# A change to a kernel

A Trainium2 kernel in raw Bass. Each change is traced through the code before it is run; then its result is given, and at the end why.

## The inputs

From the reference program:

~~~python
kernel_name = 'mk_dlrm_tower_d1_rec_r8_6635b7'
~~~

The reference program's inputs, by name, type and shape:

~~~text
r_dense_x: float32 [2048, 128]
ids: int32 [2048, 26]
tbl_0: float32 [125000, 128]
tbl_1: float32 [1000, 128]
tbl_2: float32 [12500, 128]
tbl_3: float32 [12500, 128]
tbl_4: float32 [12500, 128]
tbl_5: float32 [1000, 128]
tbl_6: float32 [12500, 128]
tbl_7: float32 [1250, 128]
tbl_8: float32 [1000, 128]
tbl_9: float32 [12500, 128]
tbl_10: float32 [1250, 128]
tbl_11: float32 [1250, 128]
tbl_12: float32 [1000, 128]
tbl_13: float32 [1000, 128]
tbl_14: float32 [1000, 128]
tbl_15: float32 [1250, 128]
tbl_16: float32 [12500, 128]
tbl_17: float32 [12500, 128]
tbl_18: float32 [12500, 128]
tbl_19: float32 [1250, 128]
tbl_20: float32 [1250, 128]
tbl_21: float32 [1000, 128]
tbl_22: float32 [1250, 128]
tbl_23: float32 [1250, 128]
tbl_24: float32 [1000, 128]
tbl_25: float32 [1000, 128]
W_top1: float32 [479, 512]
b_top1: float32 [512]
W_top2: float32 [512, 256]
b_top2: float32 [256]
W_top3: float32 [256, 1]
~~~

## The kernel

This version passes the check below. Lines that stand in the diff are not repeated here, as marked.

~~~python
from contextlib import ExitStack
import numpy as np
import concourse.bass as bass
from concourse import mybir
P = 128
B = 2048
D = 128
NF = 27
DENSE = 26
QUAD = 32
# ... lines 11 to 17 stand in the diff
COLUMN_OF = GATHERED + [DENSE] + ONEHOT
NG = len(GATHERED)
NO = len(ONEHOT)
# ... lines 21 to 34 stand in the diff
PITCH = NF + HALF
# ... lines 36 to 41 stand in the diff
ALU = mybir.AluOpType
ACT = mybir.ActivationFunctionType
def pair_order():
    return [(g, (g + k) % NF) for g in range(NF) for k in range(1, HALF + 1)]
def top1_row_order():
    first = {}
    for i in range(NF):
        for j in range(i + 1, NF):
            first[(i, j)] = len(first)
    rows = []
    for a, b in pair_order():
# ... lines 53 to 59 stand in the diff
        def psum(name, shape):
            return ctx.enter_context(nc.psum_tensor(name, shape, F32))
# ... lines 62 to 103 stand in the diff
        transposed = sem("transposed")
# ... lines 105 to 110 stand in the diff
        z1_turned = sem("z1_turned")
        z2_wrapped = sem("z2_wrapped")
        pairs_ready = sem("pairs_ready")
# ... lines 114 to 141 stand in the diff
                body(2 * i + 1, 1, False)
                body(2 * i + 2, 0, False)
            body(PAIRS - 1, (PAIRS - 1) % 2, True)
# ... lines 145 to 167 stand in the diff
            with nc.allow_non_contiguous_dma(reason="small vectors, one element per partition"):
# ... lines 169 to 192 stand in the diff
                                    pattern=[[-1, P]], channel_multiplier=1).then_inc(ident_ready, 1)
            def pair(p, par, last):
# ... lines 195 to 504 stand in the diff
        "b1": inputs["b_top1"],
        "w2": inputs["W_top2"],
        "b2": inputs["b_top2"],
        "w3": inputs["W_top3"],
    }
    for f in range(26):
        laid[f"tbl_{f}"] = inputs[f"tbl_{f}"]
    arrays, aps = {}, {}
    for name, a in laid.items():
        a = np.ascontiguousarray(a)
        arrays["in_" + name] = a
        aps[name] = nc.dram_tensor("in_" + name, a.shape, mybir.dt.from_np(a.dtype), kind="ExternalInput").ap()
    out = nc.dram_tensor("out_y", (B, 1), F32, kind="ExternalOutput").ap()
    tables = [aps.pop(f"tbl_{f}") for f in range(26)]
    build(nc, out=out, tables=tables, **aps)
    r = run(nc, [arrays], core_ids=[0])
    return r.results[0]["out_y"]
~~~

## The check

Each version is built for the chip and then run in the instruction-level simulator with its race detector on. The run must end, and the outputs must be finite and agree with the reference within bounds. A version can fail by a data race, a semaphore race, a deadlock, NaN or inf, wrong values, a read of memory that it has not written, or a refusal by the build. The simulator fills memory that was never written with NaN and refuses most reads of bytes that still belong to an earlier tile.

## Change 1, to the kernel above

~~~diff
--- before.py
+++ after.py
@@ -11,7 +11,7 @@
 SPG = P // QUAD
 GROUPS = P // SPG
 TILES = B // P
-PAIRS = B // (2 * P)
+PAIRS = TILES // 2
 S2 = 2 * P
 ONEHOT = [1, 5, 8, 12, 13, 14]
 GATHERED = [f for f in range(26) if f not in ONEHOT]
@@ -21,14 +21,11 @@
 OH_ROWS = 1000
 OH_K = 8
 OH_P = OH_ROWS // OH_K
-OH_FILLS = NO // 2
-RING = 2 * OH_K
 TCH = 4
-T_FILLS = (NG + 1 + TCH - 1) // TCH
-FRONT = 2 * T_FILLS + OH_FILLS
-GCHUNKS = 4
-CG = GROUPS // GCHUNKS
-BACK = 6
+TF = (NG + TCH - 1) // TCH
+GC = 4
+CG = GROUPS // GC
+BK = 4
 NPAIR = NF * (NF - 1) // 2
 HALF = (NF - 1) // 2
 TOP = NF - HALF
@@ -36,6 +33,7 @@
 ZK = 3
 ZP = NPAIR // ZK
 H1, H2 = 512, 256
+M1, M2 = H1 // P, H2 // P
 F32 = mybir.dt.float32
 F32R = mybir.dt.float32r
 I32 = mybir.dt.int32
@@ -53,7 +51,19 @@
         i, j = sorted((COLUMN_OF[a], COLUMN_OF[b]))
         rows.append(first[(i, j)])
     return rows + list(range(NPAIR, NPAIR + D))
-def build(nc, dense, ids, ids_t, w1, b1, w2, b2, w3, out, tables):
+def tile_steps(u, first, last):
+    tabs = [] if last else list(range(NO))[u * ((NO + 1) // 2):(u + 1) * ((NO + 1) // 2)]
+    o = [[("O", m)] for m in tabs] + [[]] * 4
+    mlp = not (first and u == 0)
+    z, l1, l2, l3 = ([("Z", 0)], [("L", 1)], [("L", 2)], [("L", 3)]) if mlp else ([], [], [], [])
+    t = [[("T", c)] for c in range(TF)]
+    g = [[("G", c)] for c in range(GC)]
+    if last and u == 1:
+        order = [t[0], t[1], z, t[2], l1, t[3], l2, l3] + t[4:] + g
+    else:
+        order = [t[0], t[1], o[0], t[2], t[3], o[1], z] + t[4:] + [l1, o[2], l2, o[3], g[0], g[1], l3, g[2], g[3]]
+    return [step for part in order for step in part]
+def build(nc, dense_t, ids, ids_t, w1, b1, w2, b2, w3, out, tables):
     with ExitStack() as ctx:
         def sb(name, shape, dt=F32):
             return ctx.enter_context(nc.sbuf_tensor(name, shape, dt))
@@ -62,42 +72,43 @@
         def sem(name):
             return ctx.enter_context(nc.semaphore(name))
         ct = sb("ct", [P, 4, GROUPS, SPG, QUAD])
-        gat = sb("gat", [P, 2, NG + 1, D])
+        gat = sb("gat", [P, 2, NG, D])
         idx = sb("idx", [P, 2, 26], I32)
         idb = sb("idb", [P, NO, S2], I32)
         tab_hi = sb("tab_hi", [P, NO, OH_K, D], F32R)
         tab_lo = sb("tab_lo", [P, NO, OH_K, D], F32R)
-        ring = sb("ring", [P, RING, S2], F32R)
+        ring = sb("ring", [P, 2, OH_K, S2], F32R)
         rowid_i = sb("rowid_i", [P, OH_K], I32)
         rowid = sb("rowid", [P, OH_K])
         ident = sb("ident", [P, P])
         z1 = sb("z1", [P, GROUPS, NF])
         z2 = sb("z2", [P, NF, PITCH])
-        zc = sb("zc", [P, 2, NPAIR])
-        zt = sb("zt", [P, 2, ZK, S2])
-        dt = sb("dt", [P, 2, S2])
+        zc = sb("zc", [P, NPAIR])
+        zt = sb("zt", [P, ZK, P])
+        dt = sb("dt", [P, 4, P])
         w1z = sb("w1z", [P, ZK, H1])
         w1d = sb("w1d", [P, H1])
-        w2s = sb("w2s", [P, H1 // P, H2])
-        w3s = sb("w3s", [P, H2 // P])
-        b1s = sb("b1s", [P, H1 // P])
-        b2s = sb("b2s", [P, H2 // P])
-        h1 = sb("h1", [P, H1 // P, S2])
-        h2 = sb("h2", [P, H2 // P, S2])
-        yrow = sb("yrow", [1, 2, S2])
-        front = psum("front", [P, 2, 512])
+        w2s = sb("w2s", [P, M1, H2])
+        w3s = sb("w3s", [P, M2])
+        b1s = sb("b1s", [P, M1])
+        b2s = sb("b2s", [P, M2])
+        h1 = sb("h1", [P, M1, P])
+        h2 = sb("h2", [P, M2, P])
+        yrow = sb("yrow", [1, P])
+        front = psum("front", [P, 2, TCH, P])
+        prod = psum("prod", [P, 512])
         gram = psum("gram", [P, 2, CG, P])
-        back = psum("back", [P, 2, 512])
+        back = psum("back", [P, 512])
         ids_in = [sem(f"ids_in{i}") for i in range(2)]
-        dense_in = [sem(f"dense_in{i}") for i in range(2)]
-        gathered = [sem(f"gathered{i}") for i in range(2)]
-        idb_in = [sem(f"idb_in{i}") for i in range(OH_FILLS)]
-        table_in = [sem(f"table_in{i}") for i in range(NO)]
+        dense_in = [sem(f"dense_in{i}") for i in range(4)]
+        gathered = [[sem(f"gathered{i}_{c}") for c in range(TF)] for i in range(2)]
+        idb_in = [sem(f"idb_in{m}") for m in range(NO)]
+        table_in = [sem(f"table_in{m}") for m in range(NO)]
         weights_in = sem("weights_in")
-        rowid_ready = sem("rowid_ready")
+        rowid_made = sem("rowid_made")
         ident_zeroed = sem("ident_zeroed")
         ident_ready = sem("ident_ready")
-        const_cast = sem("const_cast")
+        rowid_ready = sem("rowid_ready")
         pads_ready = sem("pads_ready")
         hi_ready = sem("hi_ready")
         lo_ready = sem("lo_ready")
@@ -105,6 +116,7 @@
         front_free = sem("front_free")
         built = sem("built")
         used = sem("used")
+        prod_free = sem("prod_free")
         gram_done = sem("gram_done")
         gram_act = sem("gram_act")
         gram_dve = sem("gram_dve")
@@ -114,28 +126,17 @@
         back_done = sem("back_done")
         back_free = sem("back_free")
         y_out = sem("y_out")
-        def front_index(p, k):
-            return OH_FILLS + FRONT * p + k
-        def back_index(p, k):
-            return 1 + BACK * (p - 1) + k
-        def front_bank(par, k):
-            return front_index(par, k) % 2
-        def back_bank(k):
-            return (1 + k) % 2
-        def raw_table(o):
+        def static(p, at_most):
+            return isinstance(p, int) and p <= at_most
+        def fill_columns(c):
+            return range(c * TCH, min((c + 1) * TCH, NG))
+        def front_bank(par, u, c):
+            return (TF * (2 * par + u) + c) % 2
+        def ring_half(par, m):
+            return (NO * par + m) % 2
+        def raw_table(m):
             flat = ct[:, 2:4, :, :, :].rearrange("p s g j f -> p (s g j f)")
-            return flat[0:OH_P, o * OH_K * D:(o + 1) * OH_K * D]
-        def front_fills(last_pair):
-            order = []
-            for u in range(2):
-                order += [("T", u, c) for c in range(T_FILLS)]
-            if last_pair:
-                return order
-            half = T_FILLS // 2
-            at = [half, T_FILLS, 2 * T_FILLS]
-            for n, a in enumerate(at[:OH_FILLS]):
-                order.insert(a + n, ("O", None, n))
-            return order
+            return flat[0:OH_P, m * OH_K * D:(m + 1) * OH_K * D]
         def run_pairs(eng, body):
             body(0, 0, False)
             with eng.Fori(0, (PAIRS - 2) // 2) as i:
@@ -145,23 +146,22 @@
         block = ctx.enter_context(nc.Block())
         @block.sync
         def _(sp):
-            def load_ids(t, slot):
-                sp.dma_start(idx[:, slot, :], ids[bass.ds(t * P, P), :]).then_inc(ids_in[slot], 16)
+            def load_ids(t, u):
+                sp.dma_start(idx[:, u, :], ids[bass.ds(t * P, P), :]).then_inc(ids_in[u], 16)
             def load_dense(t, slot):
-                sp.dma_start(gat[:, slot, NG, :], dense[bass.ds(t * P, P), :]).then_inc(dense_in[slot], 16)
-            def load_idb(p, n):
-                src = ids_t[2 * n:2 * n + 2, bass.ds(p * S2, S2)].unsqueeze(0).to_broadcast([P, 2, S2])
-                sp.dma_start(idb[:, 2 * n:2 * n + 2, :], src).then_inc(idb_in[n], 16)
-            for t in range(2):
-                load_ids(t, t)
-            load_idb(0, 0)
-            for o in range(NO):
-                sp.dma_start(raw_table(o), tables[ONEHOT[o]].rearrange("(p k) d -> p (k d)", k=OH_K)
-                             ).then_inc(table_in[o], 16)
-            for n in range(1, OH_FILLS):
-                load_idb(0, n)
-            for t in range(2):
-                load_dense(t, t)
+                sp.dma_start(dt[:, slot, :], dense_t[:, bass.ds(t * P, P)]).then_inc(dense_in[slot], 16)
+            def load_idb(p, m):
+                src = ids_t[m:m + 1, bass.ds(p * S2, S2)].unsqueeze(0).to_broadcast([P, 1, S2])
+                sp.dma_start(idb[:, m:m + 1, :], src).then_inc(idb_in[m], 16)
+            load_ids(0, 0)
+            for m in range(NO):
+                load_idb(0, m)
+                sp.dma_start(raw_table(m), tables[ONEHOT[m]].rearrange("(p k) d -> p (k d)", k=OH_K)
+                             ).then_inc(table_in[m], 16)
+                if m == 0:
+                    load_ids(1, 1)
+                    load_dense(0, 0)
+                    load_dense(1, 1)
             sp.dma_start(w1z[0:ZP, :, :], w1[0:NPAIR, :].rearrange("(k p) n -> p k n", p=ZP)).then_inc(weights_in, 16)
             sp.dma_start(w1d[:, :], w1[NPAIR:NPAIR + D, :]).then_inc(weights_in, 16)
             sp.dma_start(w2s[:, :, :], w2.rearrange("(k p) n -> p k n", p=P)).then_inc(weights_in, 16)
@@ -169,24 +169,21 @@
                 sp.dma_start(w3s[:, :], w3.rearrange("(k p) n -> p (k n)", p=P)).then_inc(weights_in, 16)
                 sp.dma_start(b1s[:, :], b1.rearrange("(k p) -> p k", p=P)).then_inc(weights_in, 16)
                 sp.dma_start(b2s[:, :], b2.rearrange("(k p) -> p k", p=P)).then_inc(weights_in, 16)
-            def next_idb(p, n):
-                sp.wait_ge(built, RING * (OH_FILLS * p + n + 1))
-                load_idb(p + 1, n)
             def pair(p, par, last):
                 for u in range(2):
                     t = 2 * p + u
-                    if not (isinstance(p, int) and p == 0):
-                        sp.wait_ge(gathered[u], 16 * NG * p)
+                    if not static(p, 0):
+                        sp.wait_ge(transposed, TF * (t - 1))
                         load_ids(t, u)
-                        sp.wait_ge(transposed, T_FILLS * (t - 1))
-                        load_dense(t, u)
-                    if not last:
-                        for n in ((0, 1) if u == 0 else range(2, OH_FILLS)):
-                            next_idb(p, n)
+                        load_dense(t, 2 * par + u)
+                    for kind, m in tile_steps(u, False, last):
+                        if kind == "O":
+                            sp.wait_ge(built, OH_K * (NO * p + m + 1))
+                            load_idb(p + 1, m)
             run_pairs(sp, pair)
         @block.gpsimd
         def _(pool):
-            nc.gpsimd.iota(rowid_i[:, :], pattern=[[1, OH_K]], base=0, channel_multiplier=OH_K).then_inc(rowid_ready, 1)
+            nc.gpsimd.iota(rowid_i[:, :], pattern=[[1, OH_K]], base=0, channel_multiplier=OH_K).then_inc(rowid_made, 1)
             nc.gpsimd.memset(ident[:, :], 0.0).then_inc(ident_zeroed, 1)
             pool.wait_ge(ident_zeroed, 1)
             nc.gpsimd.affine_select(out=ident[:, :], in_=ident[:, :], compare_op=ALU.not_equal, fill=1.0, base=0,
@@ -195,310 +192,243 @@
                 for u in range(2):
                     t = 2 * p + u
                     pool.wait_ge(ids_in[u], 16 * (p + 1))
-                    for i, f in enumerate(GATHERED):
-                        if i % TCH == 0 and not (isinstance(p, int) and p == 0):
-                            pool.wait_ge(transposed, T_FILLS * (t - 2) + i // TCH + 1)
-                        nc.gpsimd.indirect_dma_start(
-                            out=gat[:, u, i, :], out_offset=None, in_=tables[f][:, :],
-                            in_offset=bass.IndirectOffsetOnAxis(ap=idx[:, u, f:f + 1], axis=0),
-                        ).then_inc(gathered[u], 16)
+                    pool.nop(nofuse=True)
+                    for c in range(TF):
+                        if not static(p, 0):
+                            pool.wait_ge(transposed, TF * (t - 2) + c + 1)
+                            pool.nop(nofuse=True)
+                        for i in fill_columns(c):
+                            f = GATHERED[i]
+                            nc.gpsimd.indirect_dma_start(
+                                out=gat[:, u, i, :], out_offset=None, in_=tables[f][:, :],
+                                in_offset=bass.IndirectOffsetOnAxis(ap=idx[:, u, f:f + 1], axis=0),
+                            ).then_inc(gathered[u][c], 16)
             run_pairs(pool, pair)
         @block.tensor
         def _(pe):
-            def front_wait(p, k):
-                pe.wait_ge(front_free, front_index(p, k) - 1)
-            def transpose_fill(p, par, k, u, c):
-                front_wait(p, k)
-                bank = front_bank(par, k)
-                cols = range(c * TCH, min((c + 1) * TCH, NG + 1))
+            def transpose_fill(p, par, u, c):
+                t = 2 * p + u
+                pe.wait_ge(gathered[u][c], 16 * len(fill_columns(c)) * (p + 1))
+                if not (static(p, 0) and TF * t + c < 2):
+                    pe.wait_ge(front_free, TF * t + c - 1)
+                for n, col in enumerate(fill_columns(c)):
+                    ins = nc.tensor.transpose(front[:, front_bank(par, u, c), n, :], gat[:, u, col, :], ident[:, :])
+                ins.then_inc(transposed, 1)
+            def onehot_products(p, par, m):
+                n = NO * p + m
+                half = ring_half(par, m)
+                if not (static(p, 0) and m == 0):
+                    pe.wait_ge(prod_free, n)
+                for k in range(OH_K):
+                    pe.wait_ge(built, OH_K * n + k + 1)
+                    nc.tensor.matmul(prod[:, 0:S2], tab_hi[0:OH_P, m, k, :], ring[0:OH_P, half, k, :],
+                                     start=(k == 0), stop=False)
+                    nc.tensor.matmul(prod[:, 0:S2], tab_lo[0:OH_P, m, k, :], ring[0:OH_P, half, k, :],
+                                     start=False, stop=(k == OH_K - 1)).then_inc(used, 1)
+            def gram_chunk(p, par, u, c):
+                t = 2 * p + u
+                n = GC * t + c
                 if c == 0:
-                    pe.wait_ge(gathered[u], 16 * NG * (p + 1))
-                if NG in cols:
-                    pe.wait_ge(dense_in[u], 16 * (p + 1))
-                for n, col in enumerate(cols):
-                    ins = nc.tensor.transpose(front[:, bank, n * P:(n + 1) * P], gat[:, u, col, :], ident[:, :])
-                ins.then_inc(transposed, 1)
-            def onehot_fill(p, n, bank):
-                for a in range(2):
-                    for k in range(OH_K):
-                        m = a * OH_K + k
-                        pe.wait_ge(built, RING * (OH_FILLS * p + n) + m + 1)
-                        dst = front[:, bank, a * S2:(a + 1) * S2]
-                        nc.tensor.matmul(dst, tab_hi[0:OH_P, 2 * n + a, k, :], ring[0:OH_P, m, :],
-                                         start=(k == 0), stop=False)
-                        ins = nc.tensor.matmul(dst, tab_lo[0:OH_P, 2 * n + a, k, :], ring[0:OH_P, m, :],
-                                               start=False, stop=(k == OH_K - 1))
-                        ins.then_inc(used, 1)
-            def gram_tile(p, par, u, last):
+                    pe.wait_ge(front_free, TF * (t + 1))
+                if not (static(p, 0) and u == 0 and c < 2):
+                    pe.wait_ge(gram_act, n - 1)
+                    pe.wait_ge(gram_dve, n - 1)
+                for i in range(CG):
+                    four = ct[:, 2 * par + u, c * CG + i, :, :]
+                    ins = nc.tensor.matmul(gram[:, c % 2, i, 0:SPG * NF].rearrange("p (j f) -> p j f", j=SPG),
+                                           four.rearrange("p j f -> p (j f)"), four[:, :, 0:NF], start=True, stop=True)
+                ins.then_inc(gram_done, 1)
+            def transpose_pairs(t):
+                pe.wait_ge(pairs_ready, t + 1)
+                if not static(t, 0):
+                    pe.wait_ge(back_free, BK * t)
+                for k in range(ZK):
+                    ins = nc.tensor.transpose(back[0:ZP, k * P:(k + 1) * P], zc[:, k * ZP:(k + 1) * ZP], ident[:, :])
+                ins.then_inc(back_done, 1)
+            def layer(t, n, slot):
+                if n == 1 and static(t, 0):
+                    pe.wait_ge(weights_in, 16 * 6)
+                pe.wait_ge(back_free, BK * t + n)
+                if n == 1:
+                    for m in range(M1):
+                        dst, units = back[:, m * P:(m + 1) * P], slice(m * P, (m + 1) * P)
+                        nc.tensor.matmul(dst, w1d[:, units], dt[:, slot, :], start=True, stop=False)
+                        for k in range(ZK):
+                            ins = nc.tensor.matmul(dst, w1z[0:ZP, k, units], zt[0:ZP, k, :],
+                                                   start=False, stop=(k == ZK - 1))
+                elif n == 2:
+                    for m in range(M2):
+                        for k in range(M1):
+                            ins = nc.tensor.matmul(back[:, m * P:(m + 1) * P], w2s[:, k, m * P:(m + 1) * P], h1[:, k, :],
+                                                   start=(k == 0), stop=(k == M1 - 1))
+                else:
+                    for k in range(M2):
+                        ins = nc.tensor.matmul(back[0:1, 0:P], w3s[:, k:k + 1], h2[:, k, :],
+                                               start=(k == 0), stop=(k == M2 - 1))
+                ins.then_inc(back_done, 1)
+            for m in range(NO):
+                pe.wait_ge(hi_ready, m + 1)
+                pe.wait_ge(lo_ready, m + 1)
+                onehot_products(0, 0, m)
+            pe.wait_ge(ident_ready, 1)
+            pe.wait_ge(pads_ready, 2)
+            def pair(p, par, last):
+                for u in range(2):
+                    t = 2 * p + u
+                    for kind, n in tile_steps(u, static(p, 0), last):
+                        if kind == "T":
+                            transpose_fill(p, par, u, n)
+                        elif kind == "O":
+                            onehot_products(p + 1, 1 - par, n)
+                        elif kind == "G":
+                            gram_chunk(p, par, u, n)
+                        elif kind == "Z":
+                            transpose_pairs(t - 1)
+                        else:
+                            layer(t - 1, n, (2 * par + u - 1) % 4)
+            run_pairs(pe, pair)
+            transpose_pairs(TILES - 1)
+            for n in (1, 2, 3):
+                layer(TILES - 1, n, (TILES - 1) % 4)
+        @block.scalar
+        def _(act):
+            for m in range(NO):
+                act.wait_ge(table_in[m], 16)
+                nc.scalar.copy(tab_hi[0:OH_P, m, :, :].rearrange("p k d -> p (k d)"), raw_table(m)).then_inc(hi_ready, 1)
+            def copy_products(p, par, m):
+                act.wait_ge(used, OH_K * (NO * p + m + 1))
+                src = prod[:, 0:S2].rearrange("p (s j g) -> p s j g", s=2, j=SPG)
+                dst = ct[:, 2 * par:2 * par + 2, :, :, NG + 1 + m].rearrange("p s g j -> p s j g")
+                nc.scalar.copy(dst, src).then_inc(prod_free, 1)
+            def copy_fill(p, par, u, c):
                 t = 2 * p + u
                 slot = 2 * par + u
-                pe.wait_ge(front_free, front_index(p, front_fills(last).index(("T", u, T_FILLS - 1))) + 1)
-                for c in range(GCHUNKS):
-                    n = GCHUNKS * t + c
-                    if not (isinstance(p, int) and GCHUNKS * (2 * p + u) + c < 2):
-                        pe.wait_ge(gram_act, n - 1)
-                        pe.wait_ge(gram_dve, n - 1)
-                    for i in range(CG):
-                        g = c * CG + i
-                        ins = nc.tensor.matmul(
-                            gram[:, c % 2, i, 0:SPG * (NF)].rearrange("p (j f) -> p j f", j=SPG),
-                            ct[:, slot, g, :, :].rearrange("p j f -> p (j f)"),
-                            ct[:, slot, g, :, 0:NF], start=True, stop=True)
-                    ins.then_inc(gram_done, 1)
-            def back_wait(p, k):
-                pe.wait_ge(back_free, back_index(p, k) - 1)
-            def pair_transposes(t, tpar, index, bank, first=False):
-                pe.wait_ge(pairs_ready, t + 1)
-                if not first:
-                    pe.wait_ge(back_free, index)
-                for k in range(ZK):
-                    ins = nc.tensor.transpose(back[0:ZP, bank, k * P:(k + 1) * P],
-                                              zc[:, tpar, k * ZP:(k + 1) * ZP], ident[:, :])
-                ins.then_inc(back_done, 1)
-            def layer1(p, q):
-                for half in range(2):
-                    back_wait(p, 1 + half)
-                    if half == 0:
-                        pe.wait_ge(back_free, back_index(p, 0) + 1)
-                    for n in range(2):
-                        m = 2 * half + n
-                        dst = back[:, back_bank(1 + half), n * S2:(n + 1) * S2]
-                        for k in range(ZK):
-                            nc.tensor.matmul(dst, w1z[0:ZP, k, m * P:(m + 1) * P], zt[0:ZP, q, k, :],
-                                             start=(k == 0), stop=False)
-                        ins = nc.tensor.matmul(dst, w1d[:, m * P:(m + 1) * P], dt[:, q, :], start=False, stop=True)
-                    ins.then_inc(back_done, 1)
-            def layer2(p):
-                pe.wait_ge(back_free, back_index(p, 2) + 1)
-                for n in range(H2 // P):
-                    dst = back[:, back_bank(3), n * S2:(n + 1) * S2]
-                    for k in range(H1 // P):
-                        ins = nc.tensor.matmul(dst, w2s[:, k, n * P:(n + 1) * P], h1[:, k, :],
-                                               start=(k == 0), stop=(k == H1 // P - 1))
-                ins.then_inc(back_done, 1)
-            def layer3(p):
-                pe.wait_ge(back_free, back_index(p, 3) + 1)
-                for k in range(H2 // P):
-                    ins = nc.tensor.matmul(back[0:1, back_bank(4), 0:S2], w3s[:, k:k + 1], h2[:, k, :],
-                                           start=(k == 0), stop=(k == H2 // P - 1))
-                ins.then_inc(back_done, 1)
-            pe.wait_ge(hi_ready, NO)
-            pe.wait_ge(lo_ready, NO)
-            for n in range(OH_FILLS):
-                if n >= 2:
-                    pe.wait_ge(front_free, n - 1)
-                onehot_fill(0, n, n % 2)
-            pe.wait_ge(ident_ready, 1)
+                act.wait_ge(transposed, TF * t + c + 1)
+                if c == 0:
+                    act.wait_ge(dense_in[slot], (16 * (p // 2 + 1)) if isinstance(p, int) else 8 * (p + (2 - par)))
+                    nc.scalar.copy(ct[:, slot, :, :, NG].rearrange("p g j -> p j g"),
+                                   dt[:, slot, :].rearrange("p (j g) -> p j g", j=SPG))
+                cols = fill_columns(c)
+                src = front[:, front_bank(par, u, c), 0:len(cols), :].rearrange("p f (j g) -> p f j g", j=SPG)
+                nc.scalar.copy(ct[:, slot, :, :, cols.start:cols.stop].rearrange("p g j f -> p f j g"), src
+                               ).then_inc(front_free, 1)
+            def copy_gram(p, u, c):
+                t = 2 * p + u
+                act.wait_ge(gram_done, GC * t + c + 1)
+                if c == 0 and not (static(p, 0) and u == 0):
+                    act.wait_ge(z1_turned, t)
+                for j in (0, 1):
+                    ins = nc.scalar.copy(z1[QUAD * j:QUAD * (j + 1), c * CG:(c + 1) * CG, :],
+                                         gram[QUAD * j:QUAD * (j + 1), c % 2, :, NF * j:NF * (j + 1)])
+                ins.then_inc(gram_act, 1)
+            def copy_pairs(t):
+                act.wait_ge(back_done, BK * t + 1)
+                nc.scalar.copy(zt[0:ZP, :, :].rearrange("p k s -> p (k s)"), back[0:ZP, 0:ZK * P]).then_inc(back_free, 1)
+            def finish_layer(t, n):
+                act.wait_ge(back_done, BK * t + n + 1)
+                if n < 3:
+                    h, bias, blocks = ((h1, b1s, M1), (h2, b2s, M2))[n - 1]
+                    for m in range(blocks):
+                        ins = nc.scalar.activation(h[:, m, :], back[:, m * P:(m + 1) * P], ACT.Relu, bias=bias[:, m:m + 1])
+                    ins.then_inc(back_free, 1)
+                else:
+                    if not static(t, 0):
+                        act.wait_ge(y_out, 16 * t)
+                    nc.scalar.copy(yrow[0:1, :], back[0:1, 0:P]).then_inc(back_free, 1)
+                    act.wait_ge(back_free, BK * (t + 1))
+                    act.dma_start(out[bass.ds(t * P, P), :].rearrange("s a -> a s"), yrow[0:1, :]).then_inc(y_out, 16)
+            act.wait_ge(pads_ready, 1)
+            for m in range(NO):
+                copy_products(0, 0, m)
+            act.wait_ge(pads_ready, 2)
+            act.wait_ge(weights_in, 16 * 6)
             def pair(p, par, last):
-                first = isinstance(p, int) and p == 0
-                fills = list(enumerate(front_fills(last)))
-                half = T_FILLS // 2
-                def fill_until(kind, u, c):
-                    while fills:
-                        k, (kd, fu, fc) = fills.pop(0)
-                        if kd == "T":
-                            transpose_fill(p, par, k, fu, fc)
+                for u in range(2):
+                    t = 2 * p + u
+                    for kind, n in tile_steps(u, static(p, 0), last):
+                        if kind == "T":
+                            copy_fill(p, par, u, n)
+                        elif kind == "O":
+                            copy_products(p + 1, 1 - par, n)
+                        elif kind == "G":
+                            copy_gram(p, u, n)
+                        elif kind == "Z":
+                            copy_pairs(t - 1)
                         else:
-                            front_wait(p, k)
-                            onehot_fill(p + 1, fc, front_bank(par, k))
-                        if (kd, fu, fc) == (kind, u, c):
-                            return
-                fill_until("T", 0, T_FILLS - 1)
-                if not last:
-                    fill_until("O", None, 1)
-                if first:
-                    pe.wait_ge(pads_ready, 2)
-                gram_tile(p, par, 0, last)
-                if not first:
-                    pair_transposes(2 * p - 1, 1, back_index(p, 0), back_bank(0))
-                fill_until("T", 1, half - 1)
-                if not first:
-                    pe.wait_ge(weights_in, 16 * 6)
-                    layer1(p, 1 - par)
-                fill_until("T", 1, T_FILLS - 1)
-                if not first:
-                    layer2(p)
-                if not last:
-                    fill_until("O", None, OH_FILLS - 1)
-                if not first:
-                    layer3(p)
-                gram_tile(p, par, 1, last)
-                pair_transposes(2 * p, 0, back_index(p, 5), back_bank(5), first)
-            run_pairs(pe, pair)
-            pair_transposes(TILES - 1, 1, back_index(PAIRS, 0), back_bank(0))
-            layer1(PAIRS, (PAIRS - 1) % 2)
-            layer2(PAIRS)
-            layer3(PAIRS)
-        @block.scalar
-        def _(act):
-            for o in range(NO):
-                act.wait_ge(table_in[o], 16)
-                nc.scalar.copy(tab_hi[0:OH_P, o, :, :].rearrange("p k d -> p (k d)"), raw_table(o)).then_inc(hi_ready, 1)
-            def onehot_copy(p, n, bank, s0):
-                act.wait_ge(used, RING * (OH_FILLS * p + n + 1))
-                for a in range(2):
-                    src = front[:, bank, a * S2:(a + 1) * S2].rearrange("p (s j g) -> p s j g", s=2, j=SPG)
-                    dst = ct[:, s0:s0 + 2, :, :, NG + 1 + 2 * n + a].rearrange("p s g j -> p s j g")
-                    ins = nc.scalar.copy(dst, src)
-                ins.then_inc(front_free, 1)
-            def transpose_copy(p, par, k, u, c):
-                bank = front_bank(par, k)
-                slot = 2 * par + u
-                c0, c1 = c * TCH, min((c + 1) * TCH, NG + 1)
-                act.wait_ge(transposed, T_FILLS * (2 * p + u) + c + 1)
-                src = front[:, bank, 0:(c1 - c0) * P].rearrange("p (f j g) -> p f j g", j=SPG, g=GROUPS)
-                ins = nc.scalar.copy(ct[:, slot, :, :, c0:c1].rearrange("p g j f -> p f j g"), src)
-                if c1 == NG + 1:
-                    ins = nc.scalar.copy(dt[:, par, u * P:(u + 1) * P], front[:, bank, (NG - c0) * P:(NG - c0 + 1) * P])
-                ins.then_inc(front_free, 1)
-            def gram_copy(p, u):
-                t = 2 * p + u
-                for c in range(GCHUNKS):
-                    act.wait_ge(gram_done, GCHUNKS * t + c + 1)
-                    if c == 0 and not (isinstance(p, int) and p == 0 and u == 0):
-                        act.wait_ge(z1_turned, t)
-                    for j in (0, 1):
-                        ins = nc.scalar.copy(z1[QUAD * j:QUAD * (j + 1), c * CG:(c + 1) * CG, :],
-                                             gram[QUAD * j:QUAD * (j + 1), c % 2, :, NF * j:NF * (j + 1)])
-                    ins.then_inc(gram_act, 1)
-            def zt_copy(index, bank, q, u):
-                act.wait_ge(back_done, index + 1)
-                nc.scalar.copy(zt[0:ZP, q, :, u * P:(u + 1) * P],
-                               back[0:ZP, bank, 0:ZK * P].rearrange("p (k s) -> p k s", k=ZK)).then_inc(back_free, 1)
-            def hidden_copy(p, k, h, m, bias):
-                act.wait_ge(back_done, back_index(p, k) + 1)
-                for n in range(2):
-                    ins = nc.scalar.activation(h[:, m + n, :], back[:, back_bank(k), n * S2:(n + 1) * S2], ACT.Relu,
-                                               bias=bias[:, m + n:m + n + 1])
-                ins.then_inc(back_free, 1)
-            def y_store(p):
-                act.wait_ge(back_done, back_index(p, 4) + 1)
-                nc.scalar.copy(yrow[0:1, 0, :], back[0:1, back_bank(4), 0:S2]).then_inc(back_free, 1)
-                act.wait_ge(back_free, back_index(p, 4) + 1)
-                act.dma_start(out[bass.ds((p - 1) * S2, S2), :].rearrange("s a -> a s"), yrow[0:1, 0, :]
-                              ).then_inc(y_out, 16)
-            for n in range(OH_FILLS):
-                if n == 0:
-                    act.wait_ge(pads_ready, 1)
-                onehot_copy(0, n, n % 2, 0)
-            def pair(p, par, last):
-                first = isinstance(p, int) and p == 0
-                fills = list(enumerate(front_fills(last)))
-                half = T_FILLS // 2
-                if first:
-                    act.wait_ge(pads_ready, 2)
-                def copy_until(kind, u, c):
-                    while fills:
-                        k, (kd, fu, fc) = fills.pop(0)
-                        if kd == "T":
-                            transpose_copy(p, par, k, fu, fc)
-                        else:
-                            onehot_copy(p + 1, fc, front_bank(par, k), 2 * (1 - par))
-                        if (kd, fu, fc) == (kind, u, c):
-                            return
-                copy_until("T", 0, T_FILLS - 1)
-                if not last:
-                    copy_until("O", None, 1)
-                gram_copy(p, 0)
-                if not first:
-                    zt_copy(back_index(p, 0), back_bank(0), 1 - par, 1)
-                copy_until("T", 1, half - 1)
-                if not first:
-                    act.wait_ge(weights_in, 16 * 6)
-                    hidden_copy(p, 1, h1, 0, b1s)
-                    hidden_copy(p, 2, h1, 2, b1s)
-                copy_until("T", 1, T_FILLS - 1)
-                if not first:
-                    hidden_copy(p, 3, h2, 0, b2s)
-                if not last:
-                    copy_until("O", None, OH_FILLS - 1)
-                if not first:
-                    y_store(p)
-                gram_copy(p, 1)
-                if not first:
-                    act.wait_ge(y_out, 16 * p)
-                zt_copy(back_index(p, 5), back_bank(5), par, 0)
+                            finish_layer(t - 1, n)
             run_pairs(act, pair)
-            zt_copy(back_index(PAIRS, 0), back_bank(0), (PAIRS - 1) % 2, 1)
-            hidden_copy(PAIRS, 1, h1, 0, b1s)
-            hidden_copy(PAIRS, 2, h1, 2, b1s)
-            hidden_copy(PAIRS, 3, h2, 0, b2s)
-            y_store(PAIRS)
-            act.wait_ge(y_out, 16 * PAIRS)
+            copy_pairs(TILES - 1)
+            for n in (1, 2, 3):
+                finish_layer(TILES - 1, n)
+            act.wait_ge(y_out, 16 * TILES)
         @block.vector
         def _(dve):
+            dve.wait_ge(rowid_made, 1)
+            nc.vector.tensor_copy(rowid[:, :], rowid_i[:, :]).then_inc(rowid_ready, 1)
+            nc.vector.memset(ct[:, 0:2, :, :, NF:QUAD], 0.0).then_inc(pads_ready, 1)
             dve.wait_ge(rowid_ready, 1)
-            nc.vector.tensor_copy(rowid[:, :], rowid_i[:, :]).then_inc(const_cast, 1)
-            nc.vector.memset(ct[:, 0:2, :, :, NF:QUAD], 0.0).then_inc(pads_ready, 1)
-            for o in range(NO):
-                dve.wait_ge(hi_ready, o + 1)
-                nc.vector.tensor_sub(tab_lo[0:OH_P, o, :, :].rearrange("p k d -> p (k d)"), raw_table(o),
-                                     tab_hi[0:OH_P, o, :, :].rearrange("p k d -> p (k d)")).then_inc(lo_ready, 1)
-            dve.wait_ge(lo_ready, NO)
-            nc.vector.memset(ct[:, 2:4, :, :, NF:QUAD], 0.0).then_inc(pads_ready, 1)
-            dve.wait_ge(const_cast, 1)
-            def build_onehots(p, n):
-                dve.wait_ge(idb_in[n], 16 * (p + 1))
-                for a in range(2):
-                    for k in range(OH_K):
-                        if not (isinstance(p, int) and p == 0 and n == 0):
-                            dve.wait_ge(used, RING * (OH_FILLS * p + n - 1) + a * OH_K + k + 1)
-                        nc.vector.tensor_scalar(ring[0:OH_P, a * OH_K + k, :], idb[0:OH_P, 2 * n + a, :],
-                                                rowid[0:OH_P, k:k + 1], None, ALU.is_equal).then_inc(built, 1)
-            def gram_copy(p, u):
+            def build_onehots(p, par, m):
+                n = NO * p + m
+                dve.wait_ge(idb_in[m], 16 * (p + 1))
+                for k in range(OH_K):
+                    if not (static(p, 0) and m < 2):
+                        dve.wait_ge(used, OH_K * (n - 2) + k + 1)
+                    nc.vector.tensor_scalar(ring[0:OH_P, ring_half(par, m), k, :], idb[0:OH_P, m, :],
+                                            rowid[0:OH_P, k:k + 1], None, ALU.is_equal).then_inc(built, 1)
+            def copy_gram(p, u, c):
                 t = 2 * p + u
-                for c in range(GCHUNKS):
-                    dve.wait_ge(gram_done, GCHUNKS * t + c + 1)
-                    if c == 0 and not (isinstance(p, int) and p == 0 and u == 0):
-                        dve.wait_ge(z1_turned, t)
-                    for j in (2, 3):
-                        ins = nc.vector.tensor_copy(z1[QUAD * j:QUAD * (j + 1), c * CG:(c + 1) * CG, :],
-                                                    gram[QUAD * j:QUAD * (j + 1), c % 2, :, NF * j:NF * (j + 1)])
-                    ins.then_inc(gram_dve, 1)
-            def pick_pairs(p, u):
-                t = 2 * p + u
-                first = isinstance(p, int) and p == 0
-                dve.wait_ge(gram_act, GCHUNKS * (t + 1))
-                dve.wait_ge(gram_dve, GCHUNKS * (t + 1))
-                if not (first and u == 0):
+                dve.wait_ge(gram_done, GC * t + c + 1)
+                if c == 0 and not (static(p, 0) and u == 0):
+                    dve.wait_ge(z1_turned, t)
+                for j in (2, 3):
+                    ins = nc.vector.tensor_copy(z1[QUAD * j:QUAD * (j + 1), c * CG:(c + 1) * CG, :],
+                                                gram[QUAD * j:QUAD * (j + 1), c % 2, :, NF * j:NF * (j + 1)])
+                ins.then_inc(gram_dve, 1)
+            def pick_pairs(t):
+                dve.wait_ge(gram_act, GC * (t + 1))
+                dve.wait_ge(gram_dve, GC * (t + 1))
+                if not static(t, 0):
                     dve.wait_ge(pairs_ready, t)
                 nc.vector.transpose(z2[:, :, 0:QUAD], z1[:, :, :].rearrange("p g f -> p f g")).then_inc(z1_turned, 1)
                 dve.wait_ge(z1_turned, t + 1)
                 nc.vector.tensor_copy(z2[:, TOP:NF, NF:PITCH], z2[:, TOP:NF, 0:HALF]).then_inc(z2_wrapped, 1)
-                if not first:
-                    dve.wait_ge(back_done, BACK * (p - 1) + 1 + u)
-                flat = z2[:, :, :].rearrange("p g f -> p (g f)")
-                step = PITCH + 1
-                def window(r0, n):
-                    a = r0 * PITCH + r0 + 1
-                    return flat_windows(flat, a, n, step, HALF)
-                nc.vector.tensor_copy(zc[:, u, 0:TOP * HALF].rearrange("p (g k) -> p g k", k=HALF), window(0, TOP))
+                if not static(t, 0):
+                    dve.wait_ge(back_done, BK * (t - 1) + 1)
+                nc.vector.tensor_copy(zc[:, 0:TOP * HALF].rearrange("p (g k) -> p g k", k=HALF), windows(z2, 0, TOP))
                 dve.wait_ge(z2_wrapped, t + 1)
-                nc.vector.tensor_copy(zc[:, u, TOP * HALF:NPAIR].rearrange("p (g k) -> p g k", k=HALF),
-                                      window(TOP, HALF)).then_inc(pairs_ready, 1)
-            for n in range(OH_FILLS):
-                build_onehots(0, n)
+                nc.vector.tensor_copy(zc[:, TOP * HALF:NPAIR].rearrange("p (g k) -> p g k", k=HALF),
+                                      windows(z2, TOP, HALF)).then_inc(pairs_ready, 1)
+            for m in range(NO):
+                dve.wait_ge(hi_ready, m + 1)
+                nc.vector.tensor_sub(tab_lo[0:OH_P, m, :, :].rearrange("p k d -> p (k d)"), raw_table(m),
+                                     tab_hi[0:OH_P, m, :, :].rearrange("p k d -> p (k d)")).then_inc(lo_ready, 1)
+                build_onehots(0, 0, m)
+            dve.wait_ge(lo_ready, NO)
+            nc.vector.memset(ct[:, 2:4, :, :, NF:QUAD], 0.0).then_inc(pads_ready, 1)
             def pair(p, par, last):
-                if not last:
-                    build_onehots(p + 1, 0)
-                    build_onehots(p + 1, 1)
-                gram_copy(p, 0)
-                pick_pairs(p, 0)
-                if not last:
-                    for n in range(2, OH_FILLS):
-                        build_onehots(p + 1, n)
-                gram_copy(p, 1)
-                pick_pairs(p, 1)
+                for u in range(2):
+                    tabs = [m for kind, m in tile_steps(u, False, last) if kind == "O"]
+                    for m in tabs[:1]:
+                        build_onehots(p + 1, 1 - par, m)
+                    if not (static(p, 0) and u == 0):
+                        pick_pairs(2 * p + u - 1)
+                    for m in tabs[1:]:
+                        build_onehots(p + 1, 1 - par, m)
+                    for c in range(GC):
+                        copy_gram(p, u, c)
             run_pairs(dve, pair)
-def flat_windows(flat, start, n, step, width):
-    rows = flat[:, start:start + (n - 1) * step + width]
-    return bass.AP(tensor=rows.tensor, offset=rows.offset, ap=[list(rows.ap[0]), [step, n], [1, width]])
+            pick_pairs(TILES - 1)
+def windows(z2, row, n):
+    flat = z2[:, :, :].rearrange("p g f -> p (g f)")
+    start = row * PITCH + row + 1
+    rows = flat[:, start:start + (n - 1) * (PITCH + 1) + HALF]
+    return bass.AP(tensor=rows.tensor, offset=rows.offset, ap=[list(rows.ap[0]), [PITCH + 1, n], [1, HALF]])
 def kernel(**inputs):
     import concourse.bacc as bacc
     from concourse.bass_utils import run_bass_kernel_spmd as run
     nc = bacc.Bacc("TRN2", target_bir_lowering=False, num_devices=1)
     laid = {
-        "dense": inputs["r_dense_x"],
+        "dense_t": np.asarray(inputs["r_dense_x"]).T,
         "ids": inputs["ids"],
         "ids_t": np.ascontiguousarray(np.asarray(inputs["ids"]).T[ONEHOT]),
         "w1": np.asarray(inputs["W_top1"])[top1_row_order()],
~~~

### Trace

1. The hunks in order.
 - Constants: `PAIRS = TILES // 2` = 8; with NG = 20, NO = 6, TCH = 4: TF = 5, GC = 4, CG = 8, BK = 4, M1 = 4, M2 = 2.
 - `tile_steps` is new and drives the order on PE, ACT, SP and DVE.
 - SBUF: `gat` loses its dense column; `ring` becomes [2, 8, 256]; `zc`, `zt`, `h1`, `h2`, `yrow` shrink to one tile; `dt` gets four slots.
 - PSUM: `front`, new `prod`, `gram`, `back`.
 - Semaphores: `dense_in` ×4, `gathered` 2×5, `idb_in` ×6, new `prod_free` and `rowid_made`.
 - SP: dense arrives transposed, `idb` per table. Pool: one semaphore per chunk, plus nops. PE, ACT and DVE are rewritten. The host passes `dense_t`.

2. PSUM space: `front` is 2·4·128·4 = 4096 B (2 banks), `prod` 2048 B (1), `gram` 2·8·128·4 = 8192 B (4), `back` 2048 B (1). The sum is 8 banks, exactly full. A gram output is 108 columns inside a 128-column cell, so no matmul crosses a bank. SBUF shrinks: `ring` keeps 16384 B and the other resized buffers fall or, for `dt`, stay at 2048 B.

3. `tile_steps`. u=0 gives tables 0..2, u=1 gives 3..5. The usual order is T0 T1 O T2 T3 O Z T4 L1 O L2 G0 G1 L3 G2 G3, as `o[3]` is empty. The last tile gives T0 T1 Z T2 L1 T3 L2 L3 T4 G0..G3. PE and ACT call it with the same arguments; SP and DVE take only the "O" entries, which do not depend on `first`. `run_pairs` gives p = 0, then 1..6 from three trips, then 7; `par` equals p mod 2 throughout.

4. Startup. Can the raw tables in `ct[:, 2:4]` be overwritten early? They take 6·1024 = 6144 of 8192 elements. ACT writes `tab_hi`; DVE waits `hi_ready`, subtracts, and memsets slots 2:4 only after `lo_ready` 6. ACT's startup products go to slots 0:2, and it waits `pads_ready` 2 before the pairs. Closed.
 A startup cycle? PE m=1 waits `prod_free` 1; ACT reaches that copy after six hi copies that need only table DMAs. DVE m=2 waits `used` 1..8 from product 0, and product 0 needs nothing later. DVE waits `rowid_ready` before reading `rowid`. No cycle.

5. Ring and `prod`. n = 6p+m, and `ring_half` is (6·par+m)%2 = n%2. Build n waits `used >= 8(n-2)+k+1`, the low matmul of entry k two tables back; the high matmul stands before it, and matmuls complete in program order by the Trainium skill's TensorE page. For p+1=1, m=0: n=6, wait 33+k, met by product 4. PE waits `built >= 8n+k+1` per entry and `prod_free >= n` before start. ACT waits `used >= 8(n+1)`. The prod bank is never shared in time.

6. `idb`: SP waits `built >= 8(6p+m+1)` before load p+1; DVE waits `16(p+1)`. At p=0, m=0 this is 8, then 16 becomes 32 for pair 1. Only one load per semaphore is in flight.

7. Gathers. `gathered[u][c]` gets 4·16 per tile and PE waits 64(p+1), the full total, so mixed partial counts cannot satisfy it. Pool refills after `transposed >= 5(t-2)+c+1`; t=2, c=0 gives 1. SP reloads `idx` after `transposed >= 5(t-1)`: tile t-2 wholly transposed, hence its gathers landed. At t=2 that is 5, at t=15 it is 70. The added nops touch no memory.

8. Does dropping the dense transpose leave `dt` unordered? The slot is t%4. Counts: p=0 waits 16; p=1 waits 8·2=16; p=2 waits 8·4=32; p=6 waits 64; p=7 waits 16·4=64. Slot 2 has loads at p=1,3,5,7, so 64 is exact; slot 0 has p=0,2,4,6, also 64. PE layer 1 has no `dense_in` wait of its own, but ACT waits it, copies, and then raises `front_free`; PE's gram waits `front_free >= 5(t+1)`, before layer 1 of that tile. The read is ordered.
 Reuse: load t follows tile t-2's transposes, while layer 1 of t-4 is issued within tile t-3. PE order closes it. ACT's dense read of t-4 precedes its fill copies in a strict FIFO, and PE waited for those. Closed.

9. Front: fill index 5t+c, wait index-1, so fill index-2 is copied. Bank (5(2par+u)+c)%2 matches because 5·4 is even. The transposes fill 4·128 = 512 columns, one bank. Product columns 21..26 have no wait in the gram; ACT wrote them before the tile's fills, and `front_free` covers them.
 Slot reuse in `ct`: ACT writes pair p+1's slots after its own `gram_done` waits for all of pair p-1. Closed.

10. Gram: chunk n waits `gram_act` and `gram_dve` at n-1, so n-2 is evacuated, same half since GC is even. ACT reads partitions 0..63 and DVE 64..127, different quadrants, which the PSUM page allows at once. `z1` is rewritten only after `z1_turned >= t`.

11. Back: `transpose_pairs(t)` waits `back_free >= 4t`, layer n waits 4t+n; ACT waits `back_done` 4t+1 and 4t+n+1. Each use of the single bank alternates strictly. Does `start=True` for block m in layer 1 harm block m-1? It clears bits, not data, and block m-1 is finished. One-slot `zt`, `h1`, `h2` are rewritten after a later PE completion than their readers. `zc` waits `back_done >= 4(t-1)+1`; `z2` waits `pairs_ready >= t`. `yrow` waits `y_out >= 16t`, and its DMA waits `back_free >= 4(t+1)`.

12. Cross-engine cycle in a middle tile, t=4? DVE: build m0, pick tile 3, build m1, m2 (needs product m0), gram copies. PE: O0 needs build m0; O1 needs m1, after pick; Z needs pick 3; O2 needs m2. Pick 3 needs gram copies of tile 3 and Z of tile 2, both earlier. G2 needs G0's copies, before L3 on ACT, and L3 needs only PE's L3, which stands before G2. SP's waits at t=4 name tile 2 and pair 2's builds, made in pair 1. No cycle. At t=15 no O remains; after the loop DVE's pick 15 feeds Z and layers 1..3.

13. Values. `dense_t` is feature-major and made contiguous. The copy splits samples as (j g), as the fills and products do, into column 20, matching `COLUMN_OF`. The 32×32 DVE transpose returns partition 32j+g, the sample. Layer 1 adds w1d·dt and three 117-row blocks: 351+128 rows. Output rows are t·128 onward. The weights are waited for by PE at t=0 and by ACT before the pairs.

14. Forecast: no fault was met. The riskiest new access is PE's read of `dt` without a direct dense wait, closed by `pe.wait_ge(front_free, TF * (t + 1))` behind ACT's `dense_in` wait. The builder's treatment of `pool.nop(nofuse=True)` is left as residual doubt. The version should pass.

Verdict before the run: it passes the check (chance of passing: 90 in 100).

### Result

The version passed the check.

## Why change 1 passed

A near version failed with a data race:

~~~text
PsumBankConflict: PSUM bank conflict (core 0): Activation READ(prod) and the earlier PE WRITE(prod) both use PSUM bank 2, partitions 0-31, and nothing orders them: the earlier instruction is PE instruction #32 and engine Activation is only synchronized with PE instructions through #16.
Prior Instruction I-991 :  PE Matmult out=[dt.float32@prod_set+256:[[512, 128], [1, 256]]] in=[dt.float32r@ring_set+3840:[[4096, 125], [1, 256]], dt.float32r@tab_lo_set+1920:[[6144, 125], [1, 128]]] start_tensor_calc=False stop_tensor_calc=True tile_size=(128, 128) tile_position=(0, 0)  update:S[used]++1
[cut]
~~~

From that version to this one (the hunks that bear on the fault; 2 others are left out):

~~~diff
--- before.py
+++ after.py
@@ -97,5 +97,5 @@
         yrow = sb("yrow", [1, P])
         front = psum("front", [P, 2, TCH, P])
-        prod = psum("prod", [P, 2, S2])
+        prod = psum("prod", [P, 512])
         gram = psum("gram", [P, 2, CG, P])
         back = psum("back", [P, 512])
@@ -217,12 +217,12 @@
             def onehot_products(p, par, m):
                 n = NO * p + m
-                half = prod_half(par, m)
-                if not (static(p, 0) and m < 2):
-                    pe.wait_ge(prod_free, n - 1)
+                half = ring_half(par, m)
+                if not (static(p, 0) and m == 0):
+                    pe.wait_ge(prod_free, n)
                 for k in range(OH_K):
                     pe.wait_ge(built, OH_K * n + k + 1)
-                    nc.tensor.matmul(prod[:, half, :], tab_hi[0:OH_P, m, k, :], ring[0:OH_P, half, k, :],
+                    nc.tensor.matmul(prod[:, 0:S2], tab_hi[0:OH_P, m, k, :], ring[0:OH_P, half, k, :],
                                      start=(k == 0), stop=False)
-                    nc.tensor.matmul(prod[:, half, :], tab_lo[0:OH_P, m, k, :], ring[0:OH_P, half, k, :],
+                    nc.tensor.matmul(prod[:, 0:S2], tab_lo[0:OH_P, m, k, :], ring[0:OH_P, half, k, :],
                                      start=False, stop=(k == OH_K - 1)).then_inc(used, 1)
             def gram_chunk(p, par, u, c):
@@ -298,5 +298,5 @@
             def copy_products(p, par, m):
                 act.wait_ge(used, OH_K * (NO * p + m + 1))
-                src = prod[:, prod_half(par, m), :].rearrange("p (s j g) -> p s j g", s=2, j=SPG)
+                src = prod[:, 0:S2].rearrange("p (s j g) -> p s j g", s=2, j=SPG)
                 dst = ct[:, 2 * par:2 * par + 2, :, :, NG + 1 + m].rearrange("p s g j -> p s j g")
                 nc.scalar.copy(dst, src).then_inc(prod_free, 1)
~~~

`prod` could most easily have broken: PE fills it while ACT empties it, and the pair must never be in one PSUM bank and quadrant together. The Trainium skill's PSUM page states the rule: two engines collide there even on disjoint columns.

In this version product n starts only after `pe.wait_ge(prod_free, n)`, so ACT has finished copies 0 to n-1. ACT copies n only after `act.wait_ge(used, OH_K * (NO * p + m + 1))`, when all 16 matmuls of product n are complete. The two engines alternate.

The near version had `prod = psum("prod", [P, 2, S2])`. That is 2·256·4 = 2048 bytes, so both halves lay in one bank. Its guard let products 0 and 1 run without a wait and later asked only for `n - 1`. The message shows the result: ACT is synchronized through PE #16, the end of product 0 at `used` 8. PE #32, the last matmul of product 1, writes `prod_set+256`, the other half, in the same bank 2. The ACT instruction is likely the copy of product 0; its line is cut.

The gram evacuation by ACT and DVE shares banks but uses partitions 0 to 63 and 64 to 127, which are different quadrants. `dt` is ordered through `dense_in`, ACT's copies and `front_free`.

The trace in hindsight. The forecast was right. Step 5 decided it: `prod_free >= n` and `used >= 8(n+1)` make PE and ACT alternate on the one `prod` bank. Step 14 ranked `dt` as riskiest, while the near run shows that the `prod` wait was the delicate one.

Step 12 is false in "L3 needs only PE's L3": ACT's third layer for tile 3 also runs `act.wait_ge(y_out, 16 * t)`, a wait for 48. The store of tile 2 was issued one tile earlier, so no cycle follows. The other counts hold on recount.

The pass settles the doubt about `pool.nop(nofuse=True)` for the build and the simulator. Chip behaviour: not run.

To carry over. When a PSUM buffer is double-buffered between PE and ACT, check that each half has whole 2 KiB banks of its own; if both halves share a bank and quadrant, the producer must wait for the previous copy, not the one before it.
